# A change to a kernel

A Trainium2 kernel in Tile for eight cores. Each change is traced through the code before it is run; then its result is given, and at the end why.

## The inputs

From the reference program:

~~~python
kernel_name = 'mk_adaln_d1_jaxref_r8_2eb056'
~~~

The reference program's inputs, by name, type and shape, before any split over the cores:

~~~text
L0_attn_x: bfloat16 [2, 1024, 128]
L0_attn_W_dq: bfloat16 [128, 32]
L0_attn_W_uq: bfloat16 [32, 128]
L0_attn_W_dkv: bfloat16 [128, 32]
L0_attn_W_uk: bfloat16 [32, 128]
L0_attn_W_uv: bfloat16 [32, 128]
L0_attn_W_o: bfloat16 [128, 128]
L0_ffn_Wr1: bfloat16 [128, 32]
L0_ffn_br1: bfloat16 [32]
L0_ffn_Wr2: bfloat16 [32, 8]
L0_ffn_br2: bfloat16 [8]
L0_ffn_Ws1: bfloat16 [128, 512]
L0_ffn_bs1: bfloat16 [512]
L0_ffn_Ws2: bfloat16 [512, 128]
L0_ffn_bs2: bfloat16 [128]
L0_ffn_We1: bfloat16 [8, 128, 512]
L0_ffn_be1: bfloat16 [8, 512]
L0_ffn_We2: bfloat16 [8, 512, 128]
L0_ffn_be2: bfloat16 [8, 128]
L0_c: bfloat16 [2, 128]
L0_wmod: bfloat16 [128, 768]
~~~

## The kernel

This version passes the check below.

~~~python
import concourse.bass as bass
from concourse import mybir
import ml_dtypes
import numpy as np
F32 = mybir.dt.float32
BF16 = mybir.dt.bfloat16
ALU = mybir.AluOpType
ACTF = mybir.ActivationFunctionType
AX = mybir.AxisListType
ENG = mybir.EngineType
RG = [list(range(8))]
NEG = -1.0e30
S_LEN = 1024
NT = 8
NWARM = 0
T2 = 128
ORDER = [3, 7, 6, 5, 4, 2, 1, 0]
PIECES = [[3, 5, 6, 7], [0, 1, 2, 4]]
def runs(tiles):
    r = []
    for j, t in enumerate(tiles):
        if r and r[-1][1] + r[-1][2] == t:
            r[-1][2] += 1
        else:
            r.append([j, t, 1])
    return r
def input_shard_spec():
    cols = (None, ("core_b", "hbm"))
    return {
        "L0_attn_x": ("core_a", None, None),
        "L0_c": ("core_a", None),
        "L0_attn_W_uq": cols,
        "L0_attn_W_uk": cols,
        "L0_attn_W_uv": cols,
    }
def bc(ap, shape):
    return ap.to_broadcast(shape)
def kernel(tc, ins, outs):
    nc = tc.nc
    out = outs[0][:]
    ins = {k: v[:] for k, v in ins.items()}
    pe, act, dve, pool = nc.tensor, nc.scalar, nc.vector, nc.gpsimd
    import contextlib
    with contextlib.ExitStack() as ctx:
        ctx.enter_context(tc.manual_schedule(engines={ENG.Activation, ENG.PE, ENG.DVE, ENG.SP}))
        sb = ctx.enter_context(tc.sbuf_pool(name="sb", bufs=1))
        wk = ctx.enter_context(tc.sbuf_pool(name="wk", bufs=2))
        ps_mx = ctx.enter_context(tc.psum_pool(name="ps_mx", bufs=2))
        ps_ex = ctx.enter_context(tc.psum_pool(name="ps_ex", bufs=4))
        def bank(shape, dt, name):
            return ps_ex.tile(shape, dt, name=name, tag="ex")
        x = ins["L0_attn_x"]
        xs = sb.tile([128, NT, 128], BF16, name="xs")
        xr = x[0].rearrange("(t p) c -> p t c", p=128)
        crow = sb.tile([1, 128], BF16, name="crow")
        wmod = sb.tile([128, 6, 128], BF16, name="wmod")
        wmr = ins["L0_wmod"].rearrange("k (s d) -> k s d", s=6)
        wd = sb.tile([128, 64], BF16, name="wd")
        wu = sb.tile([32, 96], BF16, name="wu")
        for i, n in enumerate(("uq", "uk", "uv")):
            nc.gpsimd.dma_start(out=wu[:, 32 * i:32 * i + 32], in_=ins["L0_attn_W_" + n])
        nc.sync.dma_start(out=crow[:], in_=ins["L0_c"])
        nc.sync.dma_start(out=xs[:, 0:4, :], in_=xr[:, 0:4, :])
        nc.sync.dma_start(out=wd[:, 0:32], in_=ins["L0_attn_W_dq"])
        nc.sync.dma_start(out=wd[:, 32:64], in_=ins["L0_attn_W_dkv"])
        nc.sync.dma_start(out=wmod[:, 0:2, :], in_=wmr[:, 0:2, :])
        nc.sync.dma_start(out=xs[:, 4:8, :], in_=xr[:, 4:8, :])
        ftab = np.zeros((8, 128, 6), dtype=np.float32)
        for r in range(8):
            ftab[r, :, r // 4] = 1.0
            ftab[r, :, 2 + r % 4] = 1.0
        fd = nc.inline_tensor(ftab, name="c_flags")
        eye = np.eye(128, dtype=np.float32)
        mq = np.where(np.tril(np.ones((128, 128))) > 0, 0.0, NEG).astype(np.float32)
        cd = nc.inline_tensor(np.concatenate([eye, mq, mq.T], axis=1).astype(ml_dtypes.bfloat16), name="c_masks")
        masks = sb.tile([128, 3, 128], BF16, name="masks")
        nc.scalar.dma_start(out=masks[:], in_=cd[:].rearrange("p (a b) -> p a b", a=3))
        identb = masks[:, 0, :]
        maskq = masks[:, 1, :]
        maskt = masks[:, 2, :]
        identf = sb.tile([128, 128], F32, name="identf")
        wmask = sb.tile([128, 896], BF16, name="wmask")
        pool.memset(wmask[:, 0:384], 0.0)
        pool.memset(wmask[:, 512:896], 0.0)
        pool.tensor_copy(wmask[:, 384:512], maskq)
        wmaskt = sb.tile([128, 896], BF16, name="wmaskt")
        pool.memset(wmaskt[:, 0:384], 0.0)
        pool.memset(wmaskt[:, 512:896], 0.0)
        pool.tensor_copy(wmaskt[:, 384:512], maskt)
        cent = sb.tile([128, 128], F32, name="cent")
        wz = sb.tile([128, 512], BF16, name="wz")
        dve.memset(wz[:], 0.0)
        dm = ps_mx.tile([128, 2, 512], F32, name="dm", tag="mx")
        qps = ps_mx.tile([128, 2, 512], F32, name="qps", tag="mx")
        def warm(n):
            for _ in range(n):
                pe.matmul(dm[:, 0, :], lhsT=wz[:, 0:128], rhs=wz[:], start=True, stop=True)
        warm(4)
        act.preload_act_table(ACTF.Exp)
        ones1 = sb.tile([1, 1], BF16, name="ones1")
        dve.memset(ones1[:], 1.0)
        mhalf = sb.tile([128, NT], F32, name="mhalf")
        pool.memset(mhalf[:], -0.5)
        econst = sb.tile([128, 8], F32, name="econst")
        pool.memset(econst[:], 2.718281828459045)
        Qc = sb.tile([128, NT, 4, 32], BF16, name="Qc")
        Kc = sb.tile([128, NT, 4, 32], BF16, name="Kc")
        Vt = sb.tile([128, NT, 4, 32], BF16, name="Vt")
        dve.memset(Qc[:, :, :, 24:32], 0.0)
        dve.memset(Kc[:, :, :, 25:32], 0.0)
        dve.memset(Kc[:, :, :, 24:25], 1.0)
        pool.memset(Vt[:, :, :, 9:32], 0.0)
        pool.memset(Vt[:, :, :, 8:9], 1.0)
        cps = bank([128, 512], F32, "cps")
        pe.matmul(cps[:, 0:1], lhsT=crow[:], rhs=ones1[:], start=True, stop=True)
        warm(2)
        th = sb.tile([128, 1], F32, name="th")
        act.activation(th[:], cps[:, 0:1], ACTF.Tanh, scale=0.5)
        scu = sb.tile([128, 1], F32, name="scu")
        dve.scalar_tensor_tensor(scu[:], th[:], 1.0, cps[:, 0:1], ALU.add, ALU.mult)
        sc = sb.tile([128, 1], F32, name="sc")
        dve.tensor_scalar(sc[:], scu[:], 0.5, None, ALU.mult)
        sch = sb.tile([128, 2], BF16, name="sch")
        dve.tensor_scalar(sch[:, 0:1], scu[:], 0.5, None, ALU.mult)
        dve.tensor_tensor(sch[:, 1:2], sc[:], sch[:, 0:1], ALU.subtract)
        xT = sb.tile([128, S_LEN], BF16, name="xT")
        qkv = sb.tile([128, NT, 96], F32, name="qkv")
        st = sb.tile([128, NT, 6], F32, name="st")
        rstd = [sb.tile([128, 4], F32, name=f"rstd{i}") for i in range(2)]
        dd = [sb.tile([128, 4], F32, name=f"dd{i}") for i in range(2)]
        d2 = [sb.tile([128, 4], F32, name=f"d2{i}") for i in range(2)]
        s2 = [sb.tile([128, 4], F32, name=f"s2{i}") for i in range(2)]
        ve = [sb.tile([128, 4], F32, name=f"ve{i}") for i in range(2)]
        KQT = sb.tile([128, 2, S_LEN], BF16, name="KQT")
        KT = KQT[:, 0, :]
        QT = KQT[:, 1, :]
        KTs = sb.tile([128, S_LEN], BF16, name="KTs")
        QTm = sb.tile([128, S_LEN], BF16, name="QTm")
        def stats_a(ts):
            for t in ts:
                dve.bn_stats(st[:, t, :], xs[:, t, :])
        def stats_b(hf):
            stats_c(hf)
            stats_d(hf)
        def stats_c(hf):
            hs = slice(4 * hf, 4 * hf + 4)
            dve.tensor_tensor(dd[hf][:], st[:, hs, 1], st[:, hs, 4], ALU.subtract)
            dve.scalar_tensor_tensor(s2[hf][:], st[:, hs, 2], 128e-5, st[:, hs, 5], ALU.add, ALU.add)
        def stats_d(hf):
            dve.scalar_tensor_tensor(d2[hf][:], dd[hf][:], 0.25, dd[hf][:], ALU.mult, ALU.mult)
            dve.scalar_tensor_tensor(ve[hf][:], s2[hf][:], 1.0 / 128, d2[hf][:], ALU.mult, ALU.add)
            pool.tensor_tensor(rstd[hf][:], ve[hf][:], mhalf[:, 0:4], ALU.pow)
        def xtrans(hf):
            cs = slice(512 * hf, 512 * hf + 512)
            xps = bank([128, 4, 128], BF16, "xps")
            for j in range(4):
                pe.transpose(xps[:, j, :], xs[:, 4 * hf + j, :], identb)
            act.copy(xT[:, cs], xps[:].rearrange("p a b -> p (a b)"))
        dve.tensor_scalar(cent[:], identb, -1.0 / 128, None, ALU.add)
        stats_a(range(0, 4))
        stats_b(0)
        wps = bank([32, 256], BF16, "wps")
        pe.transpose(wps[:, 0:128], wd[:, 0:32], identb)
        pe.transpose(wps[:, 128:256], wd[:, 32:64], identb)
        wdt = sb.tile([32, 256], BF16, name="wdt")
        act.copy(wdt[:], wps[:])
        mps = bank([128, 512], F32, "mps")
        for i, seg in enumerate((1, 0)):
            pe.matmul(mps[:, i:i + 1], lhsT=wmod[:, seg, :], rhs=sch[:, 0:1], start=True, stop=False)
            pe.matmul(mps[:, i:i + 1], lhsT=wmod[:, seg, :], rhs=sch[:, 1:2], start=False, stop=True)
        ca1 = sb.tile([128, 1], F32, name="ca1")
        act.activation(ca1[:], mps[:, 0:1], ACTF.Copy, bias=1.0)
        sa1 = sb.tile([128, 1], F32, name="sa1")
        act.copy(sa1[:], mps[:, 1:2])
        weff_ps = bank([128, 512], F32, "weff_ps")
        pe.matmul(weff_ps[:, 0:32], lhsT=wdt[:, 0:128], rhs=wu[:, 0:32], start=True, stop=True)
        pe.matmul(weff_ps[:, 32:96], lhsT=wdt[:, 128:256], rhs=wu[:, 32:96], start=True, stop=True)
        wp = sb.tile([128, 96], F32, name="wp")
        xtrans(0)
        dve.tensor_scalar(wp[:], weff_ps[:, 0:96], ca1[:], None, ALU.mult)
        weff = sb.tile([128, 96], F32, name="weff")
        w2ps = bank([128, 512], F32, "w2ps")
        pe.matmul(w2ps[:, 0:96], lhsT=cent[:], rhs=wp[:], start=True, stop=True)
        wh = sb.tile([128, 96], BF16, name="wh")
        wl = sb.tile([128, 96], BF16, name="wl")
        act.copy(wh[:], w2ps[:, 0:96])
        act.copy(weff[:], weff_ps[:, 0:96])
        stats_a(range(4, 6))
        dve.tensor_tensor(wl[:], w2ps[:, 0:96], wh[:], ALU.subtract)
        stats_a(range(6, 8))
        xtrans(1)
        cst = sb.tile([128, 96], F32, name="cst")
        q4 = [qps[:, hf, :].rearrange("p (a b) -> p a b", a=4) for hf in range(2)]
        def qkv_mm(hf):
            for j in range(4):
                t = 4 * hf + j
                pe.matmul(q4[hf][:, j, 0:96], lhsT=xT[:, 128 * t:128 * t + 128], rhs=wh[:], start=True, stop=False)
                pe.matmul(q4[hf][:, j, 0:96], lhsT=xT[:, 128 * t:128 * t + 128], rhs=wl[:], start=False, stop=True)
        def qkv_ev(hf, c):
            hs = slice(4 * hf, 4 * hf + 4)
            w = c.stop - c.start
            dve.tensor_tensor(qkv[:, hs, c], q4[hf][:, :, c], bc(rstd[hf][:].unsqueeze(2), [128, 4, w]), ALU.mult)
        qf = [sb.tile([128, 4, 32], F32, name=f"qf{hf}") for hf in range(2)]
        def heads(ap):
            return ap.rearrange("p t (h d) -> p t h d", h=4)
        def k_split(hf):
            hs = slice(4 * hf, 4 * hf + 4)
            kin = heads(qkv[:, hs, 32:64])
            dve.tensor_copy(Kc[:, hs, :, 0:8], kin)
            act.copy(Kc[:, hs, :, 16:24], kin)
            dve.tensor_tensor(Kc[:, hs, :, 8:16], kin, Kc[:, hs, :, 0:8], ALU.subtract)
        def q_split(hf, eng):
            hs = slice(4 * hf, 4 * hf + 4)
            qin = heads(qf[hf][:])
            eng.tensor_tensor(qf[hf][:], qkv[:, hs, 0:32], bc(cst[:, 0:32].unsqueeze(1), [128, 4, 32]), ALU.add)
            eng.tensor_copy(Qc[:, hs, :, 0:8], qin)
            act.copy(Qc[:, hs, :, 8:16], qin)
            eng.tensor_tensor(Qc[:, hs, :, 16:24], qin, Qc[:, hs, :, 0:8], ALU.subtract)
        def act_ev(hf, c):
            for j in range(4):
                act.activation(qkv[:, 4 * hf + j, c], q4[hf][:, j, c], ACTF.Copy, scale=rstd[hf][:, j:j + 1])
        def split_v(hf):
            hs = slice(4 * hf, 4 * hf + 4)
            vf = sb.tile([128, 4, 32], F32, name=f"vf{hf}")
            pool.tensor_tensor(vf[:], qkv[:, hs, 64:96], bc(cst[:, 64:96].unsqueeze(1), [128, 4, 32]), ALU.add)
            pool.tensor_copy(Vt[:, hs, :, 0:8], heads(vf[:]))
        def ktrans(hf, i):
            cs = slice(512 * hf, 512 * hf + 512)
            src = (Kc, Qc)[i]
            tps = bank([128, 512], BF16, "ktps")
            for j in range(4):
                pe.transpose(tps[:, 128 * j:128 * j + 128],
                             src[:, 4 * hf + j, :, :].rearrange("p h d -> p (h d)"), identb)
            if i == 0:
                act.copy(KQT[:, i, cs], tps[:])
                for p in range(2):
                    nc.sync.dma_start(out=KTs[64 * p:64 * p + 64, cs], in_=KQT[64 - 64 * p:128 - 64 * p, 0, cs])
            elif hf:
                act.copy(KQT[:, i, cs], tps[:])
            else:
                dve.tensor_copy(KQT[:, i, cs], tps[:])
        CQ, CK, CV = slice(0, 32), slice(32, 64), slice(64, 96)
        qkv_mm(0)
        cops = bank([128, 512], F32, "cops")
        pe.matmul(cops[:, 0:96], lhsT=bc(sa1[:], [128, 128]), rhs=weff[:], start=True, stop=True)
        act.copy(cst[:], cops[:, 0:96])
        stats_c(1)
        qkv_ev(0, CK)
        qkv_ev(0, CQ)
        qkv_mm(1)
        k_split(0)
        stats_d(1)
        q_split(0, dve)
        warm(2)
        ktrans(0, 0)
        ktrans(0, 1)
        act_ev(1, slice(0, 64))
        act_ev(0, CV)
        act_ev(1, CV)
        q_split(1, pool)
        dve.tensor_copy(identf[:], identb)
        w1 = sb.tile([128, 9, 512], BF16, name="w1")
        w2 = sb.tile([128, 9, 4, 128], BF16, name="w2")
        nc.sync.dma_start(out=wmod[:, 2:6, :], in_=wmr[:, 2:6, :])
        wo = sb.tile([128, 128], BF16, name="wo")
        nc.sync.dma_start(out=wo[:], in_=ins["L0_attn_W_o"])
        pid = nc.sync.partition_id()
        flags = sb.tile([128, 6], F32, name="flags")
        nc.sync.dma_start(out=flags[:], in_=fd[bass.ds(pid, 1), :, :].rearrange("o p f -> (o p) f"))
        b1 = sb.tile([128, 128], BF16, name="b1")
        b2 = sb.tile([9, 128], BF16, name="b2")
        wr1 = sb.tile([128, 32], BF16, name="wr1")
        wr2 = sb.tile([33, 8], BF16, name="wr2")
        br1r = sb.tile([1, 32], BF16, name="br1r")
        FI = sb.tile([128, 6, 128], BF16, name="FI")
        dve.memset(b1[64:96, :], 0.0)
        r1s = [sb.tile([33, T2], BF16, name=f"r1_{i}") for i in range(2)]
        Gs = [sb.tile([T2, 9], BF16, name=f"G_{i}") for i in range(2)]
        for i in range(2):
            pool.memset(r1s[i][32:33, :], 1.0)
            pool.memset(Gs[i][:, 8:9], 1.0)
        iota8 = sb.tile([128, 8], F32, name="iota8")
        pool.iota(iota8[:], pattern=[[1, 8]], base=0, channel_multiplier=0,
                  allow_small_or_imprecise_dtypes=True)
        sbT = sb.tile([128, 1], F32, name="sbT")
        cbT = sb.tile([128, 1], F32, name="cbT")
        gs = sb.tile([128, 2, 128], F32, name="gs")
        gab = sb.tile([128, 2, 128], F32, name="gab")
        wob = sb.tile([128, 128], BF16, name="wob")
        br1 = sb.tile([32, 1], F32, name="br1")
        gbt = gab[:, 1, :]
        rgb = sb.tile([128, 128], F32, name="rgb")
        def clampg(dst, src, nm, shape):
            hi = wk.tile(shape, F32, name="hi" + nm, tag="ghi")
            lo = wk.tile(shape, F32, name="lo" + nm, tag="glo")
            sg = wk.tile(shape, F32, name="sg" + nm, tag="gsg")
            pool.tensor_scalar(hi[:], src, 0.25, None, ALU.max)
            pool.tensor_scalar(lo[:], src, -0.25, None, ALU.min)
            pool.tensor_scalar(sg[:], src, 0.0, None, ALU.is_ge)
            pool.tensor_tensor(hi[:], hi[:], lo[:], ALU.subtract)
            pool.tensor_tensor(hi[:], hi[:], sg[:], ALU.mult)
            pool.tensor_tensor(dst, hi[:], lo[:], ALU.add)
        def mod():
            gaps = bank([128, 512], F32, "gaps")
            for i, seg in enumerate((2, 5)):
                o = slice(128 * i, 128 * i + 128)
                for k in range(2):
                    pe.matmul(gaps[:, o], lhsT=bc(sch[:, k:k + 1], [128, 128]), rhs=wmod[:, seg, :],
                              start=(k == 0), stop=(k == 1))
            for i, seg in enumerate((3, 4)):
                for k in range(2):
                    pe.matmul(gaps[:, 256 + i:257 + i], lhsT=wmod[:, seg, :], rhs=sch[:, k:k + 1],
                              start=(k == 0), stop=(k == 1))
            pe.matmul(gaps[0:32, 260:261], lhsT=br1r[:], rhs=ones1[:], start=True, stop=True)
            act.copy(gs[:].rearrange("p b c -> p (b c)"), gaps[:, 0:256])
            act.copy(sbT[:], gaps[:, 256:257])
            act.activation(cbT[:], gaps[:, 257:258], ACTF.Copy, bias=1.0)
            act.copy(br1[:], gaps[0:32, 260:261])
            clampg(gab[:], gs[:], "a", [128, 2, 128])
            pool.tensor_tensor(wob[:], gab[:, 0, :], wo[:], ALU.mult)
        pm = sb.tile([128, NT, 2, 4], F32, name="pm")
        def chunks(qt):
            n = 128 * (qt + 1)
            return [(0, n)] if n <= 512 else [(0, 512), (512, n)]
        class MUnit:
            def __init__(self, qt, p, a, b):
                self.qt, self.p, self.a, self.b = qt, p, a, b
                self.last = b == 128 * (qt + 1)
            def masks(self):
                self.mx = ps_mx.tile([128, 2, 512], F32, name="mx", tag="mx")
                n = self.b - self.a
                w = 512
                pe.matmul(self.mx[:, 0, 0:w], lhsT=identb, rhs=wmask[:, 512 - n:512 - n + w] if self.last else wz[:],
                          start=True, stop=False, skip_group_check=True)
                if self.last:
                    for j in (1,):
                        pe.matmul(self.mx[:, j, self.b - 128 - self.a:self.b - self.a], lhsT=identb, rhs=maskq,
                                  start=True, stop=False, skip_group_check=True)
            def scores(self):
                qt, a, b, mx = self.qt, self.a, self.b, self.mx
                h0 = 2 * self.p
                for j in range(2):
                    hp = slice(32 * (h0 + j), 32 * (h0 + j) + 32)
                    pe.matmul(mx[:, j, 0:b - a], lhsT=QT[hp, 128 * qt:128 * qt + 128], rhs=KT[hp, a:b],
                              start=not self.last and j > 0, stop=True, skip_group_check=True,
                              tile_position=(32 * (h0 + j), 0))
                if a == 0 and self.last:
                    dve.tensor_reduce(Qc[:, qt, h0:h0 + 2, 24:25], mx[:, :, 0:b], AX.X, ALU.max, negate=True)
                else:
                    dve.tensor_reduce(pm[:, qt, a // 512, h0:h0 + 2], mx[:, :, 0:b - a], AX.X, ALU.max)
                    if a:
                        dve.tensor_reduce(Qc[:, qt, h0:h0 + 2, 24:25],
                                          pm[:, qt, :, h0:h0 + 2].rearrange("p s h -> p h s"), AX.X, ALU.max,
                                          negate=True)
        def fin(qt, p):
            q0 = 128 * qt
            rows = slice(64 - 64 * p, 128 - 64 * p)
            tps = bank([128, 512], F32, "ftps")
            pe.matmul(tps[rows, 0:128], lhsT=Qc[:, qt, 2 * p:2 * p + 2, :].rearrange("p h d -> p (h d)"), rhs=identb,
                      start=True, stop=True, tile_position=(0, 64 - 64 * p))
            act.copy(QTm[rows, q0:q0 + 128], tps[rows, 0:128])
        pts = {}
        tail = [False]
        class EUnit:
            def __init__(self, qt, p, a, b):
                self.qt, self.p, self.a, self.b = qt, p, a, b
                self.ks = list(range(a // 128, b // 128))
                self.last = b == 128 * (qt + 1)
            def masks(self):
                used = self.b - self.a
                if tail[0] and self.qt != 1:
                    self.ex2 = ps_mx.tile([128, 2, 512], F32, name="ex2", tag="mx")
                    self.exs = [self.ex2[:, 0, :], self.ex2[:, 1, :]]
                else:
                    self.ex2 = None
                    self.exs = [bank([128, 512], F32, "ex") for _ in range(2)]
                self.wide = self.qt < 4
                n = used if tail[0] else 512
                if self.wide:
                    pe.matmul(self.exs[0][:, 0:n], lhsT=identb,
                              rhs=wmaskt[:, 512 - used:512 - used + n] if self.last else wz[:, 0:n],
                              start=True, stop=False, skip_group_check=True)
                elif self.last:
                    pe.matmul(self.exs[0][:, used - 128:used], lhsT=identb, rhs=maskt, start=True,
                              stop=False, skip_group_check=True)
                if self.last:
                    for j in (1,):
                        pe.matmul(self.exs[j][:, used - 128:used], lhsT=identb, rhs=maskt, start=True,
                                  stop=False, skip_group_check=True)
            def scores(self):
                q0 = 128 * self.qt
                h0 = 2 * self.p
                for i, k in enumerate(self.ks):
                    for j in range(2):
                        g = (h0 + j + 2) % 4
                        hs_ = slice(32 * g, 32 * g + 32)
                        pe.matmul(self.exs[j][:, 128 * i:128 * i + 128], lhsT=KTs[hs_, 128 * k:128 * k + 128],
                                  rhs=QTm[hs_, q0:q0 + 128], start=(i == 0 and not self.last and (j > 0 or not self.wide)), stop=True,
                                  skip_group_check=True, tile_position=(32 * g, 0))
            def exps(self):
                used = self.b - self.a
                h0 = 2 * self.p
                if self.ex2 is not None:
                    pt2 = wk.tile([128, 2, 512], BF16, name="pt2", tag="pt2", bufs=6)
                    act.activation(pt2[:, :, 0:used], self.ex2[:, :, 0:used], ACTF.Exp, scale=float(8 ** -0.5))
                    for j in range(2):
                        for i, k in enumerate(self.ks):
                            pts[self.qt, h0 + j, k] = pt2[:, j, 128 * i:128 * i + 128]
                    return
                for j in range(2):
                    pt = wk.tile([128, 512], BF16, name="pt", tag="pt", bufs=28)
                    act.activation(pt[:, 0:used], self.exs[j][:, 0:used], ACTF.Exp, scale=float(8 ** -0.5))
                    for i, k in enumerate(self.ks):
                        pts[self.qt, h0 + j, k] = pt[:, 128 * i:128 * i + 128]
        def piece_of(qt):
            for pi, tl in enumerate(PIECES):
                if qt in tl:
                    return pi, tl.index(qt)
        accs = {}
        snds = {}
        def fill(d, n):
            for _ in range(n):
                pe.matmul(d[:], lhsT=wz[:, 0:128], rhs=wz[:], start=True, stop=True)
        def pv(qt):
            abank = bank([128, 512], F32, "accT")
            accT = abank[:, 0:128]
            for k in range(qt + 1):
                for h in range(4):
                    pe.matmul(accT[32 * h:32 * h + 32, :], lhsT=Vt[:, k, h, :], rhs=pts[qt, h, k],
                              start=(k == 0), stop=(k == qt), skip_group_check=True, tile_position=(0, 32 * h))
            accs[qt] = wk.tile([128, 128], F32, name="accs", tag="accs", bufs=3)
            if tail[0]:
                dve.tensor_copy(accs[qt][:], accT)
            else:
                act.copy(accs[qt][:], accT)
        def norm(qt):
            pi, j = piece_of(qt)
            if pi not in snds:
                snds[pi] = sb.tile([128, 8, 4, 8], BF16, name=f"snd{pi}")
            nbank = bank([128, 512], F32, "nrm")
            nrm = nbank[:, 0:36]
            selr = identf[:].rearrange("p (h d) -> p h d", h=4)[:, :, 0:9]
            pe.matmul(nrm, lhsT=accs[qt][:], rhs=selr, start=True, stop=True)
            nv = nrm.rearrange("p (h d) -> p h d", h=4)
            rc = wk.tile([128, 4], F32, name="rc", tag="rc")
            dve.reciprocal(rc[:], nv[:, :, 8])
            dve.tensor_tensor(snds[pi][:, j:8:4, :, :], bc(nv[:, :, 0:8].unsqueeze(1), [128, 2, 4, 8]),
                              bc(rc[:].unsqueeze(1).unsqueeze(3), [128, 2, 4, 8]), ALU.mult)
        def norm_first(nt):
            if 1 not in snds:
                snds[1] = sb.tile([128, 8, 4, 8], BF16, name="snd1")
            nbank = bank([128, 512], F32, "nrm")
            selr = identf[:].rearrange("p (h d) -> p h d", h=4)[:, :, 0:9]
            for j in range(nt):
                pe.matmul(nbank[:, 36 * j:36 * j + 36], lhsT=accs[PIECES[1][j]][:], rhs=selr, start=True, stop=True,
                          skip_group_check=True)
            nv = nbank[:, 0:36 * nt].rearrange("p (t h d) -> p t h d", t=nt, h=4)
            rc = wk.tile([128, nt, 4], F32, name="rcf", tag="rcf")
            dve.reciprocal(rc[:], nv[:, :, :, 8])
            for g in range(2):
                dve.tensor_tensor(snds[1][:, 4 * g:4 * g + nt, :, :], nv[:, :, :, 0:8],
                                  bc(rc[:].unsqueeze(3), [128, nt, 4, 8]), ALU.mult)
        rcvs = {}
        def send(pi):
            rcv = sb.tile([128, 8, 32], BF16, name=f"rcv{pi}")
            with tc.collective(replica_groups=RG, shared_outs=[rcv[:]], sems=1) as cc:
                n = cc.remote_dma_broadcast_einops(rcv[:], snds[pi][:].rearrange("p s h d -> p s (h d)"),
                                                   remote_sem=cc.sems[0], rearrange="R p S f -> S p R f")
                cc.wait_inc(cc.sems[0], n, acquire=[rcv[:]])
            rcvs[pi] = rcv
        class Piece:
            pass
        def post_stages(pi):
            P = Piece()
            P.pi = pi
            def s0():
                atp = bank([128, T2], F32, "atp")
                for g in range(2):
                    pe.matmul(atp[:], lhsT=rcvs[pi][:, 4 * g:4 * g + 4, :].rearrange("p r f -> p (r f)"),
                              rhs=FI[:, g, :], start=(g == 0), stop=(g == 1))
                att_t = wk.tile([128, T2], BF16, name="att_t", tag="att_t")
                dve.tensor_copy(att_t[:], atp[:])
                P.att_t = att_t
            def s1():
                yps = bank([T2, 128], F32, "yps")
                for j, t in enumerate(PIECES[pi]):
                    pe.matmul(yps[:], lhsT=FI[:, 2 + j, :], rhs=xs[:, t, :], start=(j == 0), stop=False)
                pe.matmul(yps[:], lhsT=P.att_t[:], rhs=wob[:], start=False, stop=True)
                st2 = wk.tile([T2, 6], F32, name="st2", tag="st2")
                dve.bn_stats(st2[:], yps[:])
                mv = wk.tile([T2, 2], F32, name="mv", tag="mv")
                dve.bn_aggr(mv[:], st2[:])
                ve2 = wk.tile([T2, 1], F32, name="ve2", tag="ve2")
                dve.tensor_scalar(ve2[:], mv[:, 1:2], 1e-5, None, ALU.add)
                P.x1 = sb.tile([T2, 128], F32, name=f"x1_{pi}")
                act.copy(P.x1[:], yps[:])
                rs2 = wk.tile([T2, 1], F32, name="rs2", tag="rs2")
                pool.tensor_tensor(rs2[:], ve2[:], mhalf[0:T2, 0:1], ALU.pow)
                P.yps, P.mv, P.rs2 = yps, mv, rs2
            def s1b():
                yps, mv, rs2 = P.yps, P.mv, P.rs2
                xn = wk.tile([T2, 128], F32, name="xn", tag="xn")
                P.xg = sb.tile([T2, 128], F32, name=f"xg_{pi}")
                pool.tensor_tensor(P.xg[:], P.x1[:], rgb[:], ALU.mult)
                dve.tensor_scalar(xn[:], yps[:], mv[:, 0:1], rs2[:], ALU.subtract, ALU.mult)
                P.xn = xn
            def s2():
                htp = bank([128, T2], F32, "htp")
                pe.transpose(htp[:], P.xn[:], identf[0:T2, 0:T2])
                P.hT = wk.tile([128, T2], BF16, name="hT", tag="hT")
                dve.tensor_scalar(P.hT[:], htp[:], cbT[:], sbT[:], ALU.mult, ALU.add)
            def r0():
                rps = bank([32, T2], F32, "rps")
                pe.matmul(rps[:], lhsT=wr1[:], rhs=P.hT[:], start=True, stop=True)
                dve.tensor_scalar(r1s[pi][0:32, :], rps[:], br1[:], 0.0, ALU.add, ALU.max)
            def r1_():
                lps = bank([T2, 8], F32, "lps")
                pe.matmul(lps[:], lhsT=r1s[pi][:], rhs=wr2[:], start=True, stop=True)
                g8 = wk.tile([T2, 8], F32, name="g8", tag="g8")
                i8 = wk.tile([T2, 8], mybir.dt.uint32, name="i8", tag="i8")
                lg = wk.tile([T2, 8], F32, name="lg", tag="lg")
                dve.tensor_copy(lg[:], lps[:])
                dve.max_with_indices(g8[:], i8[:], lg[:])
                nb = wk.tile([T2, 1], F32, name="nb", tag="nb")
                dve.tensor_scalar(nb[:], g8[:, 0:1], -0.5, None, ALU.mult)
                P.t8 = wk.tile([T2, 8], F32, name="t8", tag="t8")
                act.activation(P.t8[:], g8[:], ACTF.Tanh, bias=nb[:], scale=0.5)
                i8f = wk.tile([T2, 2], F32, name="i8f", tag="i8f")
                dve.tensor_copy(i8f[:], i8[:, 0:2])
                oh = wk.tile([T2, 2, 8], F32, name="oh", tag="oh")
                for k in range(2):
                    dve.tensor_scalar(oh[:, k, :], iota8[0:T2, :], i8f[:, k:k + 1], 0.5, ALU.is_equal, ALU.mult)
                P.op = wk.tile([T2, 8], F32, name="op", tag="op")
                P.om = wk.tile([T2, 8], F32, name="om", tag="om")
                dve.tensor_tensor(P.op[:], oh[:, 0, :], oh[:, 1, :], ALU.add)
                dve.tensor_tensor(P.om[:], oh[:, 1, :], oh[:, 0, :], ALU.subtract)
            def r2():
                den = wk.tile([T2, 8], F32, name="den", tag="den")
                dve.tensor_scalar(den[:], P.t8[:], -1.0, 1.0, ALU.mult, ALU.add)
                rden = wk.tile([T2, 8], F32, name="rden", tag="rden")
                dve.reciprocal(rden[:], den[:])
                ge = wk.tile([T2, 8], F32, name="ge", tag="ge")
                dve.scalar_tensor_tensor(ge[:], P.t8[:], 1.0, rden[:], ALU.add, ALU.mult)
                gz = wk.tile([T2, 1], F32, name="gz", tag="gz")
                dve.reduce_sum(gz[:], ge[:], AX.X)
                gr = wk.tile([T2, 1], F32, name="gr", tag="gr")
                dve.reciprocal(gr[:], gz[:])
                gd = wk.tile([T2, 1], F32, name="gd", tag="gd")
                dve.scalar_tensor_tensor(gd[:], ge[:, 1:2], ge[:, 0:1], gr[:], ALU.subtract, ALU.mult)
                P.tw = wk.tile([T2, 1], F32, name="tw", tag="tw")
                act.activation(P.tw[:], gd[:], ACTF.Tanh, scale=0.25)
            def r3():
                P.wgt = wk.tile([T2, 8], F32, name="wgt", tag="wgt")
                dve.scalar_tensor_tensor(P.wgt[:], P.om[:], P.tw[:], P.op[:], ALU.mult, ALU.add)
                dve.tensor_copy(Gs[pi][:, 0:8], P.wgt[:])
            def r4():
                gtp = bank([9, T2], BF16, "gtp")
                pe.transpose(gtp[:], Gs[pi][:], identb[0:T2, 0:T2])
                P.GT = wk.tile([9, T2], BF16, name="GT", tag="GT")
                dve.tensor_copy(P.GT[:], gtp[:])
            return P, [s0, s1, s1b, s2, r0, r1_, r2, r3, r4]
        order = [0, 1, 2, 3, 4, 5, 6, 7, 8]
        def ffn_stages(P):
            pairs = [order[g:g + 2] for g in range(0, 9, 2)]
            hold = {}
            oph = {}
            hpss = {}
            def upb(gi):
                es = pairs[gi]
                hps = ps_mx.tile([128, 2, 512], F32, name="hps", tag="mx")
                for i, e in enumerate(es):
                    g, r = (2, 64) if e == 8 else (i, 32 * i + 4 * e)
                    gp = slice(32 * g, 32 * g + 32)
                    pe.matmul(hps[:, i, :].rearrange("p (j t) -> p j t", j=4), lhsT=b1[gp, :],
                              rhs=bc(identb[gp, r:r + 4].unsqueeze(2), [32, 4, T2]), start=True, stop=False,
                              skip_group_check=True, tile_position=(32 * g, 0))
                hpss[gi] = hps
            def up(gi):
                es = pairs[gi]
                if gi not in hpss:
                    upb(gi)
                hps = hpss[gi]
                for i, e in enumerate(es):
                    for j in range(4):
                        pe.matmul(hps[:, i, j * T2:j * T2 + T2], lhsT=w1[:, e, 128 * j:128 * j + 128], rhs=P.hT[:],
                                  start=False, stop=True, skip_group_check=True)
                a = wk.tile([128, 2, 512], BF16, name="aT", tag="aT", bufs=3)
                act.activation(a[:, 0:len(es), 0:4 * T2], hps[:, 0:len(es), 0:4 * T2], ACTF.Silu)
                hold[gi] = a
            def down(gi):
                es = pairs[gi]
                a = hold[gi]
                ops = bank([T2, 2, 128], F32, "ops")
                for i, e in enumerate(es):
                    for j in range(4):
                        pe.matmul(ops[:, i, :], lhsT=a[:, i, j * T2:j * T2 + T2], rhs=w2[:, e, j, :],
                                  start=(j == 0), stop=(j == 3 and e != 8))
                    if e == 8:
                        pe.matmul(ops[:, i, :], lhsT=P.GT[:], rhs=b2[:], start=False, stop=True)
                oph[gi] = ops
            def accum(gi):
                es = pairs[gi]
                ops = oph[gi]
                if gi == 0:
                    P.acc = sb.tile([T2, 128], F32, name=f"facc{P.pi}")
                for i, e in enumerate(es):
                    if e == 0:
                        dve.scalar_tensor_tensor(P.acc[:], ops[:, i, :], P.wgt[:, e:e + 1], P.xg[:], ALU.mult,
                                                 ALU.add)
                    elif e == 8:
                        P.osh = ops[:, i, :]
                    else:
                        dve.scalar_tensor_tensor(P.acc[:], ops[:, i, :], P.wgt[:, e:e + 1], P.acc[:], ALU.mult,
                                                 ALU.add)
            def done():
                pi = P.pi
                dve.tensor_tensor(P.acc[:], P.osh, P.acc[:], ALU.add)
                o = sb.tile([T2, 128], BF16, name=f"o{pi}")
                dve.tensor_tensor(o[:], P.acc[:], gbt, ALU.mult)
                og = sb.tile([T2, 8, 128], BF16, name=f"og{pi}")
                with tc.collective(replica_groups=RG, shared_outs=[og[:]], sems=1) as cc:
                    n = cc.remote_dma_broadcast_einops(og[:], o[:], remote_sem=cc.sems[0], repeat="R p f -> S p R f")
                    cc.wait_inc(cc.sems[0], n, acquire=[og[:]])
                for j, t0, n in runs(PIECES[pi]):
                    for b in range(2):
                        nc.sync.dma_start(
                            out=out[b, 128 * t0:128 * t0 + 128 * n, :].rearrange("(r p) c -> p r c", p=128),
                            in_=og[:, 4 * b + j:4 * b + j + n, :])
            return ([lambda gi=gi: up(gi) for gi in range(5)], [lambda gi=gi: down(gi) for gi in range(5)],
                    [lambda gi=gi: accum(gi) for gi in range(5)], [lambda gi=gi: upb(gi) for gi in range(5)], done)
        mlist = []
        for qt in ORDER:
            us = [MUnit(qt, p, a, b) for p in range(2) for a, b in chunks(qt)]
            mlist.extend([[u] for u in us] if qt > 1 else [us])
        ready, fins, todo = [], [], []
        left = {qt: 2 * len(chunks(qt)) for qt in ORDER}
        done_q = []
        cur = [0]
        PA, sA = post_stages(0)
        PB, sB = post_stages(1)
        def norm_q(qt):
            norm(qt)
            done_q.append(qt)
            for pi, tl in enumerate(PIECES):
                if qt in tl and all(t in done_q for t in tl):
                    send(pi)
        def flush_fins(i):
            while fins and fins[0][0] <= i:
                _, qt, p = fins.pop(0)
                fin(qt, p)
                ready.extend(EUnit(qt, p, a, b) for a, b in chunks(qt))
        def slot(i, mus):
            cur[0] = i
            if not mus:
                tail[0] = True
                flush_fins(i)
            eus = [ready.pop(0)] if ready else []
            if eus and ready and eus[0].qt <= 1 and tail[0]:
                eus.append(ready.pop(0))
            for mu in mus:
                mu.masks()
            for eu in eus:
                eu.masks()
            for mu in mus:
                mu.scores()
            for eu in eus:
                eu.scores()
            flush_fins(i - 2)
            for mu in mus:
                if mu.last:
                    fins.append((i, mu.qt, mu.p))
            for eu in eus:
                eu.exps()
            due = [f for d, f in todo if d <= i]
            todo[:] = [(d, f) for d, f in todo if d > i]
            for f in due:
                f()
            for qt in {eu.qt: 0 for eu in eus}:
                left[qt] -= sum(eu.qt == qt for eu in eus)
                if left[qt] == 0:
                    todo.append((i + 1, lambda qt=qt: pv(qt)))
                    todo.append((i + 2, lambda qt=qt: norm_q(qt)))
        def load_weights():
            nc.sync.dma_start(out=b1[0:32, :], in_=ins["L0_ffn_be1"].rearrange("e (j i) -> (e j) i", i=128))
            nc.sync.dma_start(out=b1[32:64, :], in_=ins["L0_ffn_be1"].rearrange("e (j i) -> (e j) i", i=128))
            nc.sync.dma_start(out=b1[64:68, :], in_=ins["L0_ffn_bs1"].rearrange("(j i) -> j i", i=128))
            nc.sync.dma_start(out=b2[0:8, :], in_=ins["L0_ffn_be2"])
            nc.sync.dma_start(out=b2[8:9, :], in_=ins["L0_ffn_bs2"].unsqueeze(0))
            nc.sync.dma_start(out=wr1[:], in_=ins["L0_ffn_Wr1"])
            nc.sync.dma_start(out=wr2[0:32, :], in_=ins["L0_ffn_Wr2"])
            nc.sync.dma_start(out=wr2[32:33, :], in_=ins["L0_ffn_br2"].unsqueeze(0))
            nc.sync.dma_start(out=br1r[:], in_=ins["L0_ffn_br1"].unsqueeze(0))
            nc.sync.dma_start(out=w1[:, 8, :], in_=ins["L0_ffn_Ws1"])
            nc.sync.dma_start(out=w2[:, 8, :, :], in_=ins["L0_ffn_Ws2"].rearrange("(j p) c -> p j c", p=128))
            for e0 in (0, 4):
                nc.sync.dma_start(out=w1[:, e0:e0 + 4, :], in_=ins["L0_ffn_We1"][e0:e0 + 4].rearrange("e c i -> c e i"))
                for e in range(e0, e0 + 4):
                    nc.sync.dma_start(out=w2[:, e, :, :],
                                      in_=ins["L0_ffn_We2"][e].rearrange("(j p) c -> p j c", p=128))
        def half_a():
            k_split(1)
            fill(bank([128, 512], F32, "dmx"), 4)
        def half_b():
            ktrans(1, 1)
            ktrans(1, 0)
            split_v(0)
            split_v(1)
            for i in range(6):
                pool.tensor_scalar(FI[:, i, :], identb, flags[:, i:i + 1], None, ALU.mult)
            load_weights()
        for i, mu in enumerate(mlist):
            slot(i, mu)
            if i == 0:
                half_a()
            if i == 1:
                fin(*fins.pop(0)[1:])
                ready.extend(EUnit(3, 0, a, b) for a, b in chunks(3))
                half_b()
            if i == 12:
                mod()
            if i == 16:
                dve.reciprocal(rgb[:], gbt)
        tail[0] = True
        late = [f for f in fins if f[1] <= 1]
        fins[:] = [f for f in fins if f[1] > 1]
        assert len(late) == 4
        flush_fins(len(mlist))
        def eu_all(eu):
            eu.masks()
            eu.scores()
            eu.exps()
        el = {qt: [e for e in ready if e.qt == qt] for qt in ORDER}
        uA, dA, cA, bA, finA = ffn_stages(PA)
        uB, dB, cB, bB, finB = ffn_stages(PB)
        a0, a1, a1b, a2, ar0, ar1, ar2, ar3, ar4 = sA
        b0, b1_, b1b, b2_, br0, br1_, br2, br3, br4 = sB
        def fin01():
            tps = bank([128, 512], F32, "ftps")
            for qt in range(2):
                for r in range(2):
                    rows = slice(64 - 64 * r, 128 - 64 * r)
                    pe.matmul(tps[rows, 128 * qt:128 * qt + 128],
                              lhsT=Qc[:, qt, 2 * r:2 * r + 2, :].rearrange("p h d -> p (h d)"), rhs=identb,
                              start=True, stop=True, tile_position=(0, 64 - 64 * r), skip_group_check=True)
            dve.tensor_copy(QTm[:, 0:256], tps[:, 0:256])
            for _, qt, p in late:
                el[qt].extend(EUnit(qt, p, a, b) for a, b in chunks(qt))
        def E(qt):
            for e in el[qt]:
                eu_all(e)
        def filler(n):
            d = bank([128, 512], F32, "fill")
            fill(d, n)
        lead = [f for _, f in todo] if not el[4] else [lambda: pv(4), lambda: norm_q(4)]
        seq = [lambda: E(4), lambda: E(2), fin01, a0, lambda: E(1), lambda: E(0),
               lambda: act.preload_act_table(ACTF.Silu), lead[0], a1, lambda: pv(2), lambda: filler(3), lead[1],
               lambda: pv(1), lambda: pv(0), a1b, lambda: filler(3), bA[0], a2, lambda: norm_first(3), lambda: send(1),
               ar0, uA[0], ar1, uA[1], ar2, dA[0], b0, ar3, cA[0], uA[2], b1_, dA[1], cA[1], uA[3], ar4, b1b, dA[2],
               cA[2], uA[4], b2_, br0, dA[3], cA[3], uB[0], br1_, dA[4], br2, cA[4], uB[1], br3, finA, dB[0], cB[0],
               uB[2], br4, dB[1], cB[1], uB[3], dB[2], cB[2], uB[4], dB[3], cB[3], dB[4], cB[4], finB]
        for f in seq:
            f()
~~~

## The check

Each version is built for the chip and then run in the instruction-level simulator with its race detector on. The run must end, and the outputs must be finite and agree with the reference within bounds. A version can fail by a data race, a semaphore race, a deadlock, NaN or inf, wrong values, a read of memory that it has not written, or a refusal by the build. The simulator fills memory that was never written with NaN and refuses most reads of bytes that still belong to an earlier tile. Tile gives a tile its slot at its first write; tiles of one tag take their slots in the order in which the code first writes them, while other ready work may be reordered; a deadlock over slots is found when the kernel is built.

## Change 1, to the kernel above

~~~diff
--- before.py
+++ after.py
@@ -14,8 +14,8 @@
 NT = 8
 NWARM = 0
 T2 = 128
-ORDER = [3, 7, 6, 5, 4, 2, 1, 0]
-PIECES = [[3, 5, 6, 7], [0, 1, 2, 4]]
+ORDER = [3, 2, 1, 0, 7, 6, 5, 4]
+PIECES = [[0, 1, 2, 3], [4, 5, 6, 7]]
 def runs(tiles):
     r = []
     for j, t in enumerate(tiles):
@@ -368,14 +368,14 @@
                 self.last = b == 128 * (qt + 1)
             def masks(self):
                 used = self.b - self.a
-                if tail[0] and self.qt != 1:
+                if tail[0]:
                     self.ex2 = ps_mx.tile([128, 2, 512], F32, name="ex2", tag="mx")
                     self.exs = [self.ex2[:, 0, :], self.ex2[:, 1, :]]
                 else:
                     self.ex2 = None
                     self.exs = [bank([128, 512], F32, "ex") for _ in range(2)]
-                self.wide = self.qt < 4
-                n = used if tail[0] else 512
+                self.wide = self.qt < 4 or tail[0]
+                n = 512
                 if self.wide:
                     pe.matmul(self.exs[0][:, 0:n], lhsT=identb,
                               rhs=wmaskt[:, 512 - used:512 - used + n] if self.last else wz[:, 0:n],
@@ -655,7 +655,7 @@
                 tail[0] = True
                 flush_fins(i)
             eus = [ready.pop(0)] if ready else []
-            if eus and ready and eus[0].qt <= 1 and tail[0]:
+            if eus and ready and eus[0].b - eus[0].a + ready[0].b - ready[0].a <= 640:
                 eus.append(ready.pop(0))
             for mu in mus:
                 mu.masks()
@@ -708,6 +708,11 @@
             for i in range(6):
                 pool.tensor_scalar(FI[:, i, :], identb, flags[:, i:i + 1], None, ALU.mult)
             load_weights()
+        a0, a1, a1b, a2, ar0, ar1, ar2, ar3, ar4 = sA
+        b0, b1_, b1b, b2_, br0, br1_, br2, br3, br4 = sB
+        nm = len(mlist)
+        for k, f in enumerate((a0, a1, a1b, a2)):
+            todo.append((nm - 5 + k, f))
         for i, mu in enumerate(mlist):
             slot(i, mu)
             if i == 0:
@@ -716,46 +721,27 @@
                 fin(*fins.pop(0)[1:])
                 ready.extend(EUnit(3, 0, a, b) for a, b in chunks(3))
                 half_b()
-            if i == 12:
+            if i == nm - 10:
                 mod()
-            if i == 16:
+            if i == nm - 8:
                 dve.reciprocal(rgb[:], gbt)
         tail[0] = True
-        late = [f for f in fins if f[1] <= 1]
-        fins[:] = [f for f in fins if f[1] > 1]
-        assert len(late) == 4
-        flush_fins(len(mlist))
+        flush_fins(nm)
         def eu_all(eu):
             eu.masks()
             eu.scores()
             eu.exps()
-        el = {qt: [e for e in ready if e.qt == qt] for qt in ORDER}
         uA, dA, cA, bA, finA = ffn_stages(PA)
         uB, dB, cB, bB, finB = ffn_stages(PB)
-        a0, a1, a1b, a2, ar0, ar1, ar2, ar3, ar4 = sA
-        b0, b1_, b1b, b2_, br0, br1_, br2, br3, br4 = sB
-        def fin01():
-            tps = bank([128, 512], F32, "ftps")
-            for qt in range(2):
-                for r in range(2):
-                    rows = slice(64 - 64 * r, 128 - 64 * r)
-                    pe.matmul(tps[rows, 128 * qt:128 * qt + 128],
-                              lhsT=Qc[:, qt, 2 * r:2 * r + 2, :].rearrange("p h d -> p (h d)"), rhs=identb,
-                              start=True, stop=True, tile_position=(0, 64 - 64 * r), skip_group_check=True)
-            dve.tensor_copy(QTm[:, 0:256], tps[:, 0:256])
-            for _, qt, p in late:
-                el[qt].extend(EUnit(qt, p, a, b) for a, b in chunks(qt))
-        def E(qt):
-            for e in el[qt]:
-                eu_all(e)
         def filler(n):
             d = bank([128, 512], F32, "fill")
             fill(d, n)
-        lead = [f for _, f in todo] if not el[4] else [lambda: pv(4), lambda: norm_q(4)]
-        seq = [lambda: E(4), lambda: E(2), fin01, a0, lambda: E(1), lambda: E(0),
-               lambda: act.preload_act_table(ACTF.Silu), lead[0], a1, lambda: pv(2), lambda: filler(3), lead[1],
-               lambda: pv(1), lambda: pv(0), a1b, lambda: filler(3), bA[0], a2, lambda: norm_first(3), lambda: send(1),
-               ar0, uA[0], ar1, uA[1], ar2, dA[0], b0, ar3, cA[0], uA[2], b1_, dA[1], cA[1], uA[3], ar4, b1b, dA[2],
+        print("tail", [(e.qt, e.p, e.a) for e in ready], len(todo), done_q)
+        early = [f for qt in ORDER[:-1] if any(e.qt == qt for e in ready)
+                 for f in (lambda qt=qt: pv(qt), lambda qt=qt: norm_q(qt))]
+        seq = [*[lambda e=e: eu_all(e) for e in ready], *[f for _, f in todo], *early,
+               lambda: act.preload_act_table(ACTF.Silu), bA[0], lambda: pv(4), ar0, uA[0], lambda: norm_q(4), ar1,
+               uA[1], ar2, dA[0], b0, ar3, cA[0], uA[2], b1_, dA[1], cA[1], uA[3], ar4, b1b, dA[2],
                cA[2], uA[4], b2_, br0, dA[3], cA[3], uB[0], br1_, dA[4], br2, cA[4], uB[1], br3, finA, dB[0], cB[0],
                uB[2], br4, dB[1], cB[1], uB[3], dB[2], cB[2], uB[4], dB[3], cB[3], dB[4], cB[4], finB]
         for f in seq:
~~~

### Trace

1. Hunks in the diff's order.
 - `ORDER`, `PIECES`: slot order and the tile sets of both sends; touches `mlist`, `snds`, `runs`.
 - `EUnit.masks`: in the tail every unit takes `ps_mx`; `wide` also covers the tail; `n = 512`.
 - `slot`: two E units may share a slot when their widths sum to at most 640; touches tag `ex` (`ps_ex`, `bufs=4`).
 - Stage unpacking moves up; `a0, a1, a1b, a2` enter `todo` at `nm - 5 + k`.
 - `mod()` at `nm - 10`, `rgb` at `nm - 8`; `late`, `fin01`, `E`, `el` removed; `flush_fins(nm)`.
 - New `seq`, a `print`, and `early`.

2. `mlist` by hand. `us` gives one slot per unit for qt > 1 and one slot for both units of qt 1 and qt 0. Slots 0-1 are qt 3, slots 2-3 qt 2, slot 4 qt 1 (two units), slot 5 qt 0 (two units), 6-9 qt 7, 10-13 qt 6, 14-17 qt 5, 18-21 qt 4. So `nm = 22`. Tiles 4-7 of `KQT` are written by `half_b` after slot 1 and first read by a score matmul in slot 6; that order closes.

3. `PIECES`. `norm` writes `snds[pi][:, j:8:4, :, :]` for j = 0..3, so all eight destination rows are filled. `s1` selects with `FI[:, 2 + j, :]` against `xs[:, t, :]` for the same j. `runs([0,1,2,3])` is `[[0, 0, 4]]`, giving `out[b, 0:512, :]` from `og[:, 4*b:4*b+4, :]`; the second piece gives 512:1024. Every output row is written once.

4. Tail masks. A tail unit is qt 4 only (step 7). For (0, 512), not last, `wz[:, 0:512]` starts bank 0, so scores j = 0 carry no start and j = 1 starts at i = 0; the later k overwrite where bits are clear, as the Trainium skill's PSUM page states for a matmul without `first_mm`. For (512, 640), used = 128, `wmaskt[:, 384:896]` is in bounds and the mask falls on columns 0:128. Closed.

5. `fins` and `ready`, slot by slot, with `flush_fins(i - 2)`.
 - Slot 0: `fins` gets (0,3,0). Slot 1: (1,3,1); afterwards `fin(3,0)` runs and E(3,0) becomes ready.
 - Slot 2: pops E(3,0); adds (2,2,0). Slot 3: nothing ready; flush(1) does fin(3,1), E(3,1) ready; adds (3,2,1).
 - Slot 4: pops E(3,1); flush(2) does fin(2,0); adds (4,1,0), (4,1,1).
 - Slot 5: pops E(2,0); flush(3) does fin(2,1); adds (5,0,0), (5,0,1).
 - Slot 6: pops E(2,1); flush(4) does fin(1,0) and fin(1,1), so E(1,0) and E(1,1) are both ready.
 - Slot 7: pops E(1,0); the new test gives 256 + 256 = 512 <= 640, so E(1,1) is taken as well.

6. Does slot 7 fit in four `ex` banks? `tail[0]` is False, so each unit runs `self.exs = [bank([128, 512], F32, "ex") for _ in range(2)]`: four tiles of tag `ex`. Both units are wide and last: `exs[0]` is first written by the `wmaskt` matmul and `exs[1]` by the `maskt` matmul, all inside `eu.masks()`. Obtaining these four is possible: the earlier holders (`ftps` of slot 6, `ex` of E(2,1), the bank of the earlier norm) all have readers already traced. After the masks, all four slots of `ps_ex` hold slot 7's scores, and each is released only after its `act.activation(pt[:, 0:used], self.exs[j][:, 0:used], ...)` in `exps()`.
 The code's order is then: `eu.scores()`, `flush_fins(i - 2)`, and only afterwards `eu.exps()`. At i = 7, `flush_fins(5)` finds (5,0,0) at the head and calls `fin(0, 0)`. This asks for a fifth tile: `tps = bank([128, 512], F32, "ftps")`, first written by `pe.matmul(tps[rows, 0:128], ...)`. It is followed by `act.copy(QTm[rows, q0:q0 + 128], tps[rows, 0:128])`.
 Could ACT run the exponentials first and free a bank? `tc.manual_schedule(engines={ENG.Activation, ENG.PE, ENG.DVE, ENG.SP})` covers ACT and PE, so both keep code order, and the Trainium skill's ScalarE queue is strict FIFO. The copy of `fin(0, 0)` precedes both units' exps on ACT. Therefore: the `ftps` matmul waits for an `ex` slot; that slot waits for an exp; the exp stands behind the copy; the copy waits for the `ftps` matmul. The cycle has no exit.

7. Could another tile's release break it? All four slots belong to the two units; `dve` and `pool` read none of them, and the only reader of each is its exp. The pool has no fifth buffer, and `ps_mx` is another pool. The cycle holds for any timing. The earlier test, `eus[0].qt <= 1 and tail[0]`, was never true in this loop because `tail[0]` is set only in a slot without `mus`, or after the loop. The double take therefore did not meet a `fin` there.

8. Remaining slots, briefly. Slot 8 would take E(0,0) and E(0,1), with flush(6) empty; its exps precede the due `norm_q(2)` and `pv(1)` in the code, so banks return before the next request. Then `fin(7,0)` falls in slot 9, send(0) in slot 10 (norms of 3, 2, 1, 0 done), and each later slot takes one unit: 512 + 512, 512 + 384 and 512 + 256 all exceed 640. At the end `ready` holds the four qt 4 units and `todo` holds `pv(5)` and `norm_q(5)`; `early` is empty.

9. Moved stages. `a0` runs in slot 17, after send(0) in slot 10; `mod()` in slot 12 writes `wob` before `a1` (slot 18); `rgb` is written in slot 14 before `a1b` (slot 19). `yps` lives from slot 18 to 19 across `accT`, two `ex` and one `ftps`. If `ftps` has to wait for `yps`, it waits on the DVE `xn` instruction, which needs only `rs2`, `mv` and earlier DVE work; no cycle there. `pv(4)` and `norm_q(4)` in `seq` precede `b0`, so `rcvs[1]` exists; `done_q` then holds 7, 6, 5, 4. No fault found here.

10. Weighing. The only fault is the fifth `ex` bank in slot 7; it does not depend on timing and comes before any value is compared. The other moves close. Expected: a deadlock over PSUM slots, found when the kernel is built. The remaining doubt is that the builder's manual schedule is not printed.

Verdict before the run: it deadlocks (chance of passing: 6 in 100).

### Result

The version deadlocked.

~~~text
concourse.bass_interp.DeadlockException: Deadlock detected!
Tile ftps_576 (needed by I-577, InstMatmult from kernel.py::359) is waiting for a slot of tag 'ex' of pool 'ps_ex' (bufs=4); all of that tag's slots are held by ex_556, ex_557, ex_560, ex_561.
If the tiles on a line above must be live at the same time, raise bufs= for their tag or give some of them another tag.
Core 0, ins I-578, InstTensorCopy from kernel.py::361 deadlocked waiting for instruction I-577, InstMatmult from kernel.py::359 to complete in instruction I-578
Core 0, ins I-580, InstMatmult from kernel.py::359 deadlocked waiting for instruction I-577, InstMatmult from kernel.py::359 to start in instruction I-580
Core 0, ins I-581, InstTensorCopy from kernel.py::361 deadlocked waiting for instruction I-580, InstMatmult from kernel.py::359 to complete in instruction I-581
Core 0, ins I-581, InstTensorCopy from kernel.py::361 deadlocked waiting for instruction I-578, InstTensorCopy from kernel.py::361 to start in instruction I-581
Core 0, ins I-583, InstActivation from kernel.py::412 deadlocked waiting for instruction I-581, InstTensorCopy from kernel.py::361 to start in instruction I-583
Core 0, ins I-585, InstActivation from kernel.py::412 deadlocked waiting for instruction I-583, InstActivation from kernel.py::412 to start in instruction I-585
Core 0, ins I-587, InstActivation from kernel.py::412 deadlocked waiting for instruction I-585, InstActivation from kernel.py::412 to start in instruction I-587
Core 0, ins I-591, InstMatmult from kernel.py::429 deadlocked waiting for instruction I-580, InstMatmult from 
~~~

## Trying a fix

Step 6 found it: `ex_556`, `ex_557`, `ex_560` and `ex_561` are slot 7's four score banks, and `ftps_576` for I-577 is the fifth. I-583's exp stands behind copies I-578 and I-581. Keeping the pairing, the repair emits both units' `exps()` before `flush_fins(i - 2)`.

~~~diff
--- before.py
+++ after.py
@@ -666,5 +666,4 @@
             for eu in eus:
                 eu.scores()
-            flush_fins(i - 2)
             for mu in mus:
                 if mu.last:
@@ -672,4 +671,5 @@
             for eu in eus:
                 eu.exps()
+            flush_fins(i - 2)
             due = [f for d, f in todo if d <= i]
             todo[:] = [(d, f) for d, f in todo if d > i]
~~~

All four `ex` readers now precede the `fin` copies on ACT, so each `ftps` finds a bank. Entries of slot i are still not flushed by `i - 2`, and `ready` grows before the next slot as before. Slot 8 again needs four banks, whose earlier readers are all traced. With `yps` live, single units need at most three more. A hidden value or collective fault in the untested tail order remains the risk, though steps 8 and 9 recount cleanly. Chance of passing: 87 in 100.

The patched version passed the check.

The run confirms that the deadlock is gone and no second fault shows; the patched version was not run on a chip. The patch cures the fault for the check. It moves `flush_fins(i - 2)` behind the exponentials in every slot, also where a single unit left banks free. What it gives up is that ACT may issue the `fin` copies before those exponentials. The pairing stays whole.

## Why change 1 failed

A tile of a full tag can be written only after the last use of a tile that holds a slot, so that use must not stand behind the new tile's own reader on one in-order engine. The order comes from the code under `manual_schedule`. In the first passing kernel the pairing needed `tail[0]`, which no slot of the loop had set: one E unit held two banks of tag `ex`, and two were left for `ftps`.

On a chip. The build stops while the instructions are being ordered, so no program exists and nothing reaches a chip.

The trace in hindsight. The forecast before the run of the change was right. Step 6 decided it, and step 5's slot count brought it there. The message also shows the second `fin` (I-580, I-581), which step 6 left uncounted. One step misquotes its support: step 4 says "A tail unit is qt 4 only (step 7)", but that is shown in step 8, where four qt 4 units remain in `ready`. The doubt in step 10 over the unprinted schedule is settled: the printed waits keep the code's order. Step 9 found no cycle over `yps`, and the patched version, which keeps those stages, passed.

To carry over. When a change lets one slot of the loop take two units, look at each later request for a tile of the same tag and count the tiles whose last use comes after that request in the code. If those tiles fill the tag, and each of their last uses waits for the new tile, directly or through the order of an engine, nothing can free a buffer. Tiles whose last use comes before the request in the code, such as an earlier `ftps` with its copy, need not be added.
